# A change to a kernel

A Trainium2 kernel in raw Bass. Each change is traced through the code before it is run; then its result is given, and at the end why.

## The inputs

The reference program's inputs, by name, type and shape:

~~~text
L0_attn_x: float32 [4, 1024, 256]
L0_attn_wq: float32 [256, 256]
L0_attn_bq: float32 [256]
L0_attn_wk: float32 [256, 256]
L0_attn_bk: float32 [256]
L0_attn_wv: float32 [256, 256]
L0_attn_bv: float32 [256]
L0_attn_wo: float32 [256, 256]
L0_attn_bo: float32 [256]
L0_ffn_wqkv: float32 [2, 256, 1536]
L0_ffn_q_scale: float32 [2, 64]
L0_ffn_k_scale: float32 [2, 64]
L0_ffn_wo: float32 [2, 512, 256]
L0_ffn_ln_g: float32 [2, 256]
L0_ffn_ln_b: float32 [2, 256]
L0_ffn_w1: float32 [2, 256, 1364]
L0_ffn_b1: float32 [2, 1364]
L0_ffn_w2: float32 [2, 682, 256]
L0_ffn_b2: float32 [2, 256]
~~~

## The kernel

This version passes the check below. Parts that the changes do not touch are left out, as marked.

~~~python
import concourse.bass as bass
import numpy as np
from concourse import mybir
from contextlib import ExitStack
F32 = mybir.dt.float32
BF16 = mybir.dt.bfloat16
ALU = mybir.AluOpType
ACT = mybir.ActivationFunctionType
AX = mybir.AxisListType
P = 128
B, T, D = 4, 1024, 256
KD = D // P
NT = T // P
CH = 512
NC = T // CH
TC = CH // P
H1, HD1 = 16, 16
HG = 4
NG = H1 // HG
GF = HG * HD1
VW = 32
TERMS = ((0, 0), (0, 1), (0, 2), (1, 0), (1, 1), (2, 0))
STK = len(TERMS) * HD1
# ... lines 24 to 30 left out
    def __init__(self, sem, per, credit=0):
        self.sem, self.per, self.credit = sem, per, credit
    def of(self, iteration, item):
        return iteration * self.per + (item + 1 + self.credit)
def wait_apart(eng, passed, sem, value):
    eng.wait_ge(sem, value)
    eng.sem_inc(passed, 1)
def prepare(nc, x_all, ident, neg_half, passed, a):
    with ExitStack() as ctx:
        sb = lambda name, shape, dt=F32: ctx.enter_context(nc.sbuf_tensor(name, shape, dt))
        ps = lambda name, shape: ctx.enter_context(nc.psum_tensor(name, shape, F32))
        sem = lambda name: ctx.enter_context(nc.semaphore(name))
# ... lines 43 to 56 left out
        turned = [ps(f"turned{i}", [P, CH]) for i in range(2)]
        v_ps = [ps(f"v_ps{i}", [P, CH]) for i in range(2)]
        qk_ps = [ps(f"qk_ps{i}", [P, CH]) for i in range(2)]
# ... lines 60 to 83 left out
        def _(sp):
# ... lines 85 to 105 left out
            for b in range(B):
                for t in range(NT):
                    sp.wait_ge(v_copied.sem, v_copied.of(b, t))
                    sp.dma_start(a["v_scratch"][b * NG:(b + 1) * NG, :, t, :].rearrange("g p n -> p g n"),
                                 v_out[:, t % 2].rearrange("p (g h) w -> p g (h w)", g=NG)).then_inc(v_stored[t % 2], 16)
                    if t % 4 == 3:
                        if t == 3 and b + 2 < B:
                            load_x(b + 2)
                        for m in range(2 * KD):
# ... lines 115 to 117 left out
                            for half in range(2):
                                g = b * NG + (m % KD) * 2 + half
                                sp.dma_start(a["qk_scratch"][m // KD, g, :, :, c0:c0 + CH].rearrange("s f t -> f s t"),
                                             parts[half * GF:(half + 1) * GF, i % 4]).then_inc(parts_stored[i % 4], 16)
# ... lines 122 to 126 left out
        def _(dve):
# ... lines 128 to 178 left out
        def _(pool):
# ... lines 180 to 188 left out
                    pool.wait_ge(mid_ready.sem, mid_ready.of(b, i))
                    pool.tensor_tensor(parts[:, i % 4, 2, :], rest[:, i % 2, :], parts[:, i % 4, 1, :],
                                       ALU.subtract).then_inc(low_ready.sem, 1)
                for i in range(NI):
                    pool.wait_ge(high_ready.sem, high_ready.of(b, i))
                    pool.wait_ge(low_ready.sem, low_ready.of(b, i - 2))
                    pool.tensor_tensor(rest[:, i % 2, :], full[:, i % 2, :], parts[:, i % 4, 0, :],
                                       ALU.subtract).then_inc(rest_ready.sem, 1)
                    if i % 4 >= 1:
                        low(i - 1)
                    if i % 4 == 3:
                        low(i)
        @block.scalar
        def _(act):
            act.sem_inc(xn_t_ready.sem, xn_t_ready.credit)
            act.sem_inc(full_ready.sem, full_ready.credit)
            act.wait_ge(scaled_bias, 1)
            with act.Fori(0, B) as b:
                def copy_turned(t):
                    act.wait_ge(turned_ready.sem, turned_ready.of(b, t))
                    act.wait_ge(qk_ready.sem, qk_ready.of(b, (t // TC + 1) * 2 * KD - 1 - NI))
                    act.copy(xn_t[:, :, t * P:(t + 1) * P],
                             turned[t % 2][:, 0:D].rearrange("p (k t) -> p k t", k=KD)).then_inc(xn_t_ready.sem, 1)
                def copy_qk(i):
                    m = i % (2 * KD)
                    act.wait_ge(qk_ready.sem, qk_ready.of(b, i))
                    act.wait_ge(rest_ready.sem, rest_ready.of(b, i - 2))
                    act.activation(full[:, i % 2, :], qk_ps[i % 2][:, :], ACT.Identity, bias=b_qk[:, m:m + 1],
                                   scale=HD1 ** -0.5 if m < KD else 1.0).then_inc(full_ready.sem, 1)
                for c in range(NC):
                    for t in range(c * TC, (c + 1) * TC):
                        copy_turned(t)
                    for i in range(c * 2 * KD, (c + 1) * 2 * KD):
                        copy_qk(i)
        @block.tensor
        def _(pe):
            pe.sem_inc(turned_ready.sem, turned_ready.credit)
            pe.sem_inc(v_ready.sem, v_ready.credit)
            pe.sem_inc(qk_ready.sem, qk_ready.credit)
            pe.wait_ge(weights_in, 96)
            with pe.Fori(0, B) as b:
                def turn(t):
                    pe.wait_ge(xn_ready.sem, xn_ready.of(b, t))
                    pe.wait_ge(xn_t_ready.sem, xn_t_ready.of(b, t - 2))
                    for k in range(KD):
                        mm = pe.transpose(turned[t % 2][:, k * P:(k + 1) * P], xn[:, t % 2, k * P:(k + 1) * P], ident[:, :])
                    mm.then_inc(turned_ready.sem, 1)
                def project_v(t):
                    pe.wait_ge(xn_t_ready.sem, xn_t_ready.of(b, t))
                    pe.wait_ge(v_copied.sem, v_copied.of(b, t - 2))
                    for k in range(KD):
                        mm = pe.matmul(v_ps[t % 2][:, 0:D], xn_t[:, k, t * P:(t + 1) * P], w_v[:, k, :],
                                       start=k == 0, stop=k == KD - 1)
                    mm.then_inc(v_ready.sem, 1)
                def project_qk(c, m):
                    i = c * 2 * KD + m
                    pe.wait_ge(full_ready.sem, full_ready.of(b, i - 2))
                    for k in range(KD):
                        mm = pe.matmul(qk_ps[i % 2][:, :], w_qk[:, k, m * P:(m + 1) * P], xn_t[:, k, c * CH:(c + 1) * CH],
                                       start=k == 0, stop=k == KD - 1)
                    mm.then_inc(qk_ready.sem, 1)
                for c in range(NC):
                    turn(c * TC)
                    for t in range(c * TC + 1, (c + 1) * TC):
                        turn(t)
                        project_v(t - 1)
                    project_v((c + 1) * TC - 1)
                    for m in range(2 * KD):
                        project_qk(c, m)
SETS = [(c, kt) for c in range(NC) for kt in range((c + 1) * TC)]
NS = len(SETS)
DIAGONAL = [n for n, (c, kt) in enumerate(SETS) if kt >= c * TC]
def first_query(c, kt):
    return max(0, kt - c * TC) * P
PIECES = [(qt, k0, min(CH, (qt + 1) * P - k0)) for qt in range(NT) for k0 in range(0, (qt + 1) * P, CH)]
# ... lines 264 to 271 stand in the diff
        ps = lambda name: ctx.enter_context(nc.psum_tensor(name, [P, CH], F32))
        sem = lambda name: ctx.enter_context(nc.semaphore(name))
# ... lines 274 to 301 stand in the diff
        att_ready = count("att_ready", NC, 1)
        att_stored = [sem(f"att_stored{c}") for c in range(NC)]
        stack_in = [sem(f"stack_in{s}") for s in range(SLOTS)]
        shift_ones = sem("shift_ones")
        LOAD = 16 * (2 * len(TERMS) + 1)
        block = ctx.enter_context(nc.Block())
        def groups(eng, group, first):
            first((0, 0))
            group((0, 0), None, (0, 1))
            with eng.Fori(0, B - 1) as r:
                for s in range(1, SLOTS + 1):
                    at = lambda s: (r + s // SLOTS, s % SLOTS)
# ... lines 314 to 319 stand in the diff
        def _(sp):
            for c in range(NC):
                sp.sem_inc(att_stored[c], 16)
            def load(g):
                slot = g % SLOTS
                if g >= SLOTS:
                    sp.wait_ge(pv_done.sem, when(pv_done, (g // SLOTS - 1, slot), NS, NS - 1))
                for r, (qp, kp) in enumerate(TERMS):
                    for stack, which, part in ((q_stack, 0, qp), (k_stack, 1, kp)):
                        sp.dma_start(stack[r * HD1:(r + 1) * HD1, slot, :, :],
                                     a["qk_scratch"][which, g, part].rearrange("(h d) t -> d h t", d=HD1))\
                            .then_inc(stack_in[slot], 16)
                sp.dma_start(v_sb[:, slot], a["v_scratch"][g]).then_inc(stack_in[slot], 16)
            def store(g, c):
# ... lines 334 to 346 stand in the diff
        def _(pe):
            for c in (pv_done, shift_ready):
                pe.sem_inc(c.sem, c.credit)
# ... lines 350 to 384 stand in the diff
                q0 = first_query(c, kt)
                pe.wait_ge(exp_done.sem, when(exp_done, group, NS * HG, n * HG + HG - 1))
                if n in DIAGONAL:
                    pe.wait_ge(masked.sem, when(masked, group, len(DIAGONAL), DIAGONAL.index(n)))
                if kt == 0:
# ... lines 390 to 468 stand in the diff
        @block.vector
# ... lines 470 to 493 stand in the diff
                dve.wait_ge(ot_ready.sem, when(ot_ready, group, NC, c))
                dve.reciprocal(inv_sum[:, c], ot[:, :, :, HD1]).then_inc(summed.sem, 1)
                dve.wait_ge(summed.sem, when(summed, group, NC, c))
                dve.wait_ge(att_stored[c], (group[0] * SLOTS + group[1]) * 16 + 16)
                dve.tensor_tensor(att[:, c], ot[:, :, :, 0:HD1],
# ... lines 499 to 514 stand in the diff
            groups(dve, group_work, first)
        @block.gpsimd
        def _(pool):
            pool.memset(k_stack[STK:STK + SHIFT, :, :, :], 1.0).then_inc(shift_ones, 1)
            def group_work(group, previous, following):
# ... lines 520 to 526 stand in the diff
def project_causal(nc, x_all, ident, neg_half, passed, a):
    with ExitStack() as ctx:
        sb = lambda name, shape, dt=F32: ctx.enter_context(nc.sbuf_tensor(name, shape, dt))
        ps = lambda name: ctx.enter_context(nc.psum_tensor(name, [P, CH], F32))
        sem = lambda name: ctx.enter_context(nc.semaphore(name))
        count = lambda name, credit=0, per=NT: Count(sem(name), per, credit)
        w_o = sb("w_o", [P, KD, D])
        b_o = sb("b_o", [P, D])
        att = sb("att_in", [P, 4, NG, GF])
        att_t = sb("att_t", [P, 2, KD, P])
        x_bias = sb("x_bias", [P, 2, D])
        x1 = sb("x1", [P, 4, D])
        stats = sb("stats1", [P, 2, 6])
        mean_var = sb("mean_var1", [P, 4, 2])
        var_eps = sb("var_eps1", [P, 2])
        rstd = sb("rstd1", [P, 4])
        xn = sb("xn1", [P, 2, D])
        xn_t = sb("xn1_t", [P, NC, KD, CH])
        at_ps = [ps(f"at_ps{i}") for i in range(2)]
        y_ps = [ps(f"y_ps{i}") for i in range(2)]
        xt_ps = [ps(f"xt_ps{i}") for i in range(2)]
        weights_in = sem("w_o_in")
        att_in = [sem(f"att_in{i}") for i in range(4)]
        at_ready = count("at_ready", 4)
        att_t_ready = count("att_t_ready", 2)
        y_ready = count("y_ready", 2)
        x_bias_ready = count("x_bias_ready")
        x1_ready = count("x1_ready", 2)
        counted = count("counted1")
        averaged = count("averaged1")
        var_ready = count("var_ready1")
        rstd_ready = count("rstd_ready1")
        xn_ready = count("xn1_ready", 4)
        xt_ready = count("xt_ready", 2)
        xt_copied = count("xt_copied", 2)
        x1_stored = [sem(f"x1_stored{i}") for i in range(4)]
        xt_stored = [sem(f"xt_stored{i}") for i in range(NC)]
        block = ctx.enter_context(nc.Block())
        @block.sync
        def _(sp):
            sp.dma_start(w_o[:, :, :], a["wo"].rearrange("(k p) n -> p k n", p=P)).then_inc(weights_in, 16)
            sp.dma_start(b_o[:, :], a["bo"].partition_broadcast(P)).then_inc(weights_in, 16)
            for s in x1_stored + xt_stored:
                sp.sem_inc(s, 16)
            def load(i):
                b, t = i // NT, i % NT
                sp.wait_ge(at_ready.sem, at_ready.of(b, t - 4))
                sp.dma_start(att[:, t % 4], a["att_scratch"][b * NG:(b + 1) * NG, t * P:(t + 1) * P, :]
                             .rearrange("g p n -> p g n")).then_inc(att_in[t % 4], 16)
            for i in range(4):
                load(i)
            for i in range(B * NT):
                b, t = i // NT, i % NT
                sp.wait_ge(x1_ready.sem, x1_ready.of(b, t))
                sp.dma_start(a["x1_scratch"][b, t * P:(t + 1) * P, :], x1[:, t % 4]).then_inc(x1_stored[t % 4], 16)
                if i + 4 < B * NT:
                    load(i + 4)
                if t % TC == TC - 1:
                    c = t // TC
                    sp.wait_ge(xt_copied.sem, xt_copied.of(b, t))
                    sp.dma_start(a["xt_scratch"][b, :, :, c * CH:(c + 1) * CH].rearrange("k p t -> p k t"),
                                 xn_t[:, c]).then_inc(xt_stored[c], 16)
            for s in x1_stored:
                sp.wait_ge(s, 16 * (B * NT // 4 + 1))
            for s in xt_stored:
                sp.wait_ge(s, 16 * (B + 1))
        @block.tensor
        def _(pe):
            for c in (at_ready, y_ready, xt_ready):
                pe.sem_inc(c.sem, c.credit)
            pe.wait_ge(weights_in, 32)
            with pe.Fori(0, B) as b:
                def turn_att(t):
                    pe.wait_ge(att_in[t % 4], b * (16 * NT // 4) + 16 * (t // 4 + 1))
                    pe.wait_ge(att_t_ready.sem, att_t_ready.of(b, t - 2))
# ... lines 602 to 625 left out
        def _(act):
            for c in (att_t_ready, xt_copied):
                act.sem_inc(c.sem, c.credit)
            with act.Fori(0, B) as b:
                for s in range(NT + 3):
                    if s < NT:
                        act.wait_ge(at_ready.sem, at_ready.of(b, s))
                        act.wait_ge(y_ready.sem, y_ready.of(b, s - 2))
                        act.copy(att_t[:, s % 2], at_ps[s % 2][:, 0:D].rearrange("p (k t) -> p k t", k=KD))\
                           .then_inc(att_t_ready.sem, 1)
                    if s >= 3:
# ... lines 637 to 640 left out
                        act.copy(xn_t[:, c, :, (t % TC) * P:(t % TC + 1) * P],
                                 xt_ps[t % 2][:, 0:D].rearrange("p (k t) -> p k t", k=KD)).then_inc(xt_copied.sem, 1)
        @block.gpsimd
        def _(pool):
# ... lines 645 to 661 left out
        def _(dve):
# ... lines 663 to 685 left out
PAIRS = H2 // 2
PW = 2 * WIN
WPC = CH // WIN
UNITS = NT * PAIRS
GROUPS = UNITS // 2
# ... lines 691 to 697 left out
def layers(nc, ident, neg_half, passed, a):
    with ExitStack() as ctx:
        sb = lambda name, shape, dt=F32: ctx.enter_context(nc.sbuf_tensor(name, shape, dt))
        sem = lambda name: ctx.enter_context(nc.semaphore(name))
        count = lambda name, per, credit=0: Count(sem(name), per, credit)
        qkv_ps = ctx.enter_context(nc.psum_tensor("qkv_ps", [P, 3 * CH], F32))
        turn_ps, s0, s1, pt_ps, o_ps = [ctx.enter_context(nc.psum_tensor(n, [P, CH], F32))
                                        for n in ("turn_ps2", "s2_ps0", "s2_ps1", "pt_ps2", "o_ps2")]
        q_ps, v_ps, s_ps = qkv_ps[:, 0:2 * CH], qkv_ps[:, 2 * CH:3 * CH], (s0, s1)
        pair = ((s0, s1), (pt_ps, o_ps))
# ... lines 708 to 732 left out
        negmax = sb("negmax2", [P, 4, 2])
# ... lines 734 to 766 left out
        s_ready = count("s_ready2", UNITS, 8)
        s_masked = count("s_masked", 2 * UNITS, 4)
        exp_done = count("exp_done2", 2 * UNITS)
# ... lines 770 to 773 left out
        pv_done = count("pv_done2", GROUPS, 2)
        o_copied = count("o_copied2", NT, 1)
# ... lines 776 to 793 left out
        def _(sp):
            def load_qkv_weights(l):
                dmas = [(w_qkv[:, :, :], a["wqkv"][l].rearrange("(k p) n -> p k n", p=P))]
                half = HD2 // 2
                for j, name in ((0, "q_scale"), (2, "k_scale")):
                    dmas += [(head_scale[:, j, :], a[name][l].partition_broadcast(P)),
                             (head_scale[:, j + 1, 0:half], a[name][l, half:HD2].partition_broadcast(P)),
                             (head_scale[:, j + 1, half:HD2], a[name][l, 0:half].partition_broadcast(P))]
# ... lines 802 to 860 left out
        def _(pe):
            for c in (v_ready, turned, s_ready, pt_ready, pv_done, wo_ready):
                pe.sem_inc(c.sem, c.credit)
            pe.wait_ge(pads, 3)
            def project(it, w, part):
                if w == 0 and part == 0:
                    pe.wait_ge(qkv_go.sem, qkv_go.of(it, 0))
                if part < 2:
# ... lines 869 to 871 left out
                for k in range(KD):
                    mm = pe.matmul(qkv_ps[:, part * CH:(part + 1) * CH], x_in[:, k, w * P:(w + 1) * P],
                                   w_qkv[:, k, part * INNER:(part + 1) * INNER], start=k == 0, stop=k == KD - 1)
                if part == 1:
                    mm.then_inc(q_ready.sem, 1)
                if part == 2:
# ... lines 878 to 885 left out
            def attention(it):
                def scores(u):
# ... lines 888 to 892 left out
                    k0 = max(0, w - 1) * P
                    for h in range(2):
                        p, side = place(u, h)
                        r = slice(side * HD2, (side + 1) * HD2)
                        mm = pe.matmul(s_ps[u % 2][:, (h + 1) * PW - ((w + 1) * P - k0):(h + 1) * PW],
                                       q_t[r, w % 2, p, :], k_t[r, p, k0:(w + 1) * P], start=True, stop=True)
                    mm.then_inc(s_ready.sem, 1)
                def turn_probs(u):
# ... lines 901 to 905 left out
                    for h in range(2):
                        for kt in range(0 if w else 1, 2):
                            mm = pe.transpose(pt_ps[:, (h * 2 + kt) * P:(h * 2 + kt + 1) * P],
                                              p_sb[:, u % 4, h, kt * P:(kt + 1) * P], ident[:, :])
                    mm.then_inc(pt_ready.sem, 1)
                def values(g):
# ... lines 912 to 914 left out
                    if 2 * g % PAIRS == 0:
                        pe.wait_ge(o_copied.sem, o_copied.of(it, w - 1))
                    for h in range(2):
                        for kt in range(0 if w else 1, 2):
                            for u in (2 * g, 2 * g + 1):
                                p, side = place(u, h)
                                head = 2 * p + side
                                mm = pe.matmul(o_ps[side * HD2:(side + 1) * HD2, p * P:(p + 1) * P],
                                               v_sb[:, w - 1 + kt, head * HD2:(head + 1) * HD2],
                                               p_t[:, u % 4, h, kt, :], start=kt == (0 if w else 1), stop=kt == 1,
                                               tile_position=(0, side * HD2))
                    mm.then_inc(pv_done.sem, 1)
# ... lines 927 to 938 left out
            def feed_forward(it, more):
                def project_out(c, m):
# ... lines 941 to 945 left out
                    pe.wait_ge(o_copied.sem, o_copied.of(it, (c + 1) * WPC - 1))
# ... lines 947 to 965 left out
                def up(c, j):
# ... lines 967 to 970 left out
                    elif i == HT:
                        pe.wait_ge(hidden_ready.sem, hidden_ready.of(it, i - 1))
                    elif i == HT + 1:
                        pe.wait_ge(out_ready.sem, out_ready.of(it, KD - 1))
                    elif i > 1:
                        pe.wait_ge(hidden_ready.sem, hidden_ready.of(it, i - 2))
                    rows = P if j < HT - 1 else HL
                    for part in range(2):
                        f0 = part * HID + j * P
                        for k in range(KD):
                            mm = pe.matmul(up_pair(c, j)[part][0:rows, :], w_up[:, k, f0:f0 + rows], hn_t[:, c, k, :],
# ... lines 982 to 999 left out
                if more:
                    for part in range(3):
                        project(it + 1, 0, part)
                for j in range(2, HT):
                    up(0, j)
                if more:
                    for part in range(3):
                        project(it + 1, 1, part)
# ... lines 1008 to 1013 left out
                if more:
                    turn(it + 1, 0, 1)
                    for part in range(3):
                        project(it + 1, 2, part)
# ... lines 1018 to 1021 left out
            for w in range(AHEAD):
                for part in range(3):
                    project(0, w, part)
# ... lines 1025 to 1033 left out
        def _(act):
            for c in (squared, v_copied, turn_copied, pt_copied, o_copied):
# ... lines 1036 to 1040 left out
            def copy_v(it, w):
                act.wait_ge(v_ready.sem, v_ready.of(it, w))
                act.copy(v_sb[:, w, :], v_ps).then_inc(v_copied.sem, 1)
            def copy_turned(it, w, j):
                act.wait_ge(turned.sem, turned.of(it, 2 * w + j))
                if j == 0:
                    act.wait_ge(s_ready.sem, s_ready.of(it, (w - 1) * PAIRS - 1))
                dst = q_t[:, w % 2, :, :] if j == 0 else k_t[:, :, w * P:(w + 1) * P]
                act.copy(dst, turn_ps[:, :].rearrange("p (h t) -> p h t", h=PAIRS)).then_inc(turn_copied.sem, 1)
            def attention(it):
                def exponentials(u):
                    k0 = 0 if u // PAIRS else WIN
                    for h in range(2):
                        act.wait_ge(s_masked.sem, s_masked.of(it, 2 * u + h))
                        act.activation(p_sb[:, u % 4, h, k0:PW], p_sb[:, u % 4, h, k0:PW], ACT.Exp, scale=-1.0,
                                       bias=negmax[:, u % 4, h:h + 1],
                                       accum_out=total[:, u % 4, h:h + 1]).then_inc(exp_done.sem, 1)
                def copy_probs(u):
                    k0 = 0 if u // PAIRS else 1
                    act.wait_ge(pt_ready.sem, pt_ready.of(it, u))
                    act.wait_ge(pv_done.sem, pv_done.of(it, u // 2 - 2))
                    act.copy(p_t[:, u % 4, :, k0:2, :],
                             pt_ps[:, :].rearrange("p (h k t) -> p h k t", h=2, k=2)[:, :, k0:2, :])\
                       .then_inc(pt_copied.sem, 1)
                def copy_output(w):
                    act.wait_ge(pv_done.sem, pv_done.of(it, (w + 1) * PAIRS // 2 - 1))
                    if w == 0:
                        act.wait_ge(wo_ready.sem, wo_ready.of(it, -1))
                    act.copy(o_t[:, :, w * P:(w + 1) * P], o_ps[:, :].rearrange("p (h t) -> p h t", h=PAIRS))\
                       .then_inc(o_copied.sem, 1)
                for u in range(UNITS + 3):
# ... lines 1072 to 1074 left out
                    if u < UNITS:
                        exponentials(u)
# ... lines 1077 to 1131 left out
        def _(pool):
# ... lines 1133 to 1178 left out
            def feed_forward(it, more):
                for c in range(NC):
                    t = slice(c * TC, (c + 1) * TC)
# ... lines 1182 to 1194 left out
        def _(dve):
# ... lines 1196 to 1199 left out
            def sums(it, w):
                dve.wait_ge(squared.sem, squared.of(it, w))
                dve.wait_ge(clamped.sem, clamped.of(it, w - 1))
                dve.tensor_reduce(sum_sq[:, 0, :], heads(squares[:, :]), AX.X, ALU.add).then_inc(summed.sem, 1)
# ... lines 1204 to 1209 left out
            def times_sin(it, w):
# ... lines 1211 to 1214 left out
                half = HD2 // 2
                for j in range(2):
                    src = heads(qn[:, j * INNER:(j + 1) * INNER])
                    dst = heads(rot_s[:, j * INNER:(j + 1) * INNER])
                    for to in range(2):
                        o, i = slice(to * half, (to + 1) * half), slice((1 - to) * half, (2 - to) * half)
                        dve.tensor_tensor(dst[:, :, o], src[:, :, i], turn_by[:, w, 2 * j + 1, o].unsqueeze(1)
                                          .to_broadcast([P, H2, half]), ALU.mult).then_inc(sin_ready.sem, 1)
            def attention(it):
                def mask_scores(u):
                    k0 = 0 if u // PAIRS else WIN
                    for h in range(2):
                        if h == 0:
                            wait_apart(dve, passed, s_ready.sem, s_ready.of(it, u))
                            wait_apart(dve, passed, pt_ready.sem, pt_ready.of(it, u - 4))
                        dve.tensor_tensor_reduce(p_sb[:, u % 4, h, k0:PW], s_ps[u % 2][:, h * PW + k0:(h + 1) * PW],
                                                 band[:, k0:PW], 1.0, BIG, ALU.add, ALU.min,
                                                 negmax[:, u % 4, h:h + 1]).then_inc(s_masked.sem, 1)
                def invert_sums(u):
                    dve.wait_ge(exp_done.sem, exp_done.of(it, 2 * u + 1))
                    dve.reciprocal(inv_total[:, u % 4, :], total[:, u % 4, :]).then_inc(inv_sum.sem, 1)
                def scale_probs(u):
                    k0 = 0 if u // PAIRS else WIN
                    wait_apart(dve, passed, inv_sum.sem, inv_sum.of(it, u))
                    for h in range(2):
                        dve.tensor_scalar(p_sb[:, u % 4, h, k0:PW], p_sb[:, u % 4, h, k0:PW],
# ... lines 1241 to 1254 left out
            def feed_forward(it, more):
                def residual(c, m):
# ... lines 1257 to 1259 left out
                    s = slice(m + c * CH, m + (c + 1) * CH)
# ... lines 1261 to 1283 left out
                def output(c, m):
                    dve.wait_ge(down_ready.sem, down_ready.of(it, c * KD + m))
                    dve.wait_ge(out_stored[m], it * (16 * NC) + 16 * (c + 1))
                    s = slice(m + c * CH, m + (c + 1) * CH)
# ... lines 1288 to 1328 left out
def finish(nc, ident, a):
    with ExitStack() as ctx:
        sb = lambda name, shape, dt=F32: ctx.enter_context(nc.sbuf_tensor(name, shape, dt))
        sem = lambda name: ctx.enter_context(nc.semaphore(name))
# ... lines 1333 to 1342 left out
        def _(sp):
            for s in stored:
                sp.sem_inc(s, 16)
            def load(i):
                b, c = i // NC, i % NC
                if b:
                    sp.wait_ge(added.sem, added.of(b - 1, (c + 1) * TC - 1))
                sp.dma_start(y_t[:, c], a["xt_scratch"][b, :, :, c * CH:(c + 1) * CH].rearrange("k p t -> p k t"))\
                    .then_inc(loaded[c], 16)
                sp.dma_start(x1[:, c], a["x1_scratch"][b, c * CH:(c + 1) * CH, :].rearrange("(t p) d -> p t d", p=P))\
                    .then_inc(loaded[c], 16)
            for i in range(NC):
                load(i)
            for i in range(B * NC):
# ... lines 1357 to 1360 left out
                if i + NC < B * NC:
                    load(i + NC)
# ... lines 1363 to 1365 left out
        def _(pe):
# ... lines 1367 to 1377 left out
        def _(dve):
# ... lines 1379 to 1387 left out
def build(nc, a):
    with ExitStack() as ctx:
        sb = lambda name, shape, dt=F32: ctx.enter_context(nc.sbuf_tensor(name, shape, dt))
        ident = sb("ident", [P, P])
        ident_b = sb("ident_b", [P, P], BF16)
        causal_b = sb("causal_b", [P, P], BF16)
# ... lines 1394 to 1397 left out
        with nc.Block() as block:
            @block.gpsimd
            def _(pool):
                pool.memset(ident[:, :], 0.0).then_inc(zeroed, 1)
                pool.memset(ident_b[:, :], 0.0).then_inc(zeroed, 1)
                pool.memset(causal_b[:, :], 0.0).then_inc(zeroed, 1)
                pool.memset(neg_half[:, :], -0.5).then_inc(zeroed, 1)
                pool.wait_ge(zeroed, 4)
                for m in (ident, ident_b):
                    pool.affine_select(out=m[:, :], in_=m[:, :], compare_op=ALU.not_equal, fill=1.0, base=0,
                                       pattern=[[-1, P]], channel_multiplier=1).then_inc(drawn, 1)
                pool.affine_select(out=causal_b[:, :], in_=causal_b[:, :], compare_op=ALU.is_ge, fill=-1e30, base=0,
                                   pattern=[[-1, P]], channel_multiplier=1).then_inc(drawn, 1)
                pool.wait_ge(drawn, 3)
        with nc.sbuf_tensor("x_all", [P, B * NT, D], F32) as x_all:
            prepare(nc, x_all, ident, neg_half, passed, a)
            causal_attention(nc, ident, ident_b, causal_b, passed, a)
# ... lines 1415 to 1417 left out
def rotary_tables():
    f = np.float32
    half = np.arange(0, HD2, 2, dtype=f)
    inv_freq = (f(1.0) / f(10000.0) ** (half / f(HD2))).astype(f)
    t = np.arange(T, dtype=f)
    angle = t[:, None] * inv_freq[None, :]
    base = ((half + f(0.4 * HD2)) / f(1.4 * HD2)).astype(f)
# ... lines 1425 to 1435 left out
def kernel(**inputs):
# ... lines 1437 to 1440 left out
    arrays = {short: np.ascontiguousarray(inputs[name]) for short, name in _NAMES.items()}
    arrays["rotary"] = rotary_tables()
    a = {n: nc.dram_tensor(f"in_{n}", list(x.shape), mybir.dt.from_np(x.dtype), kind="ExternalInput").ap()
         for n, x in arrays.items()}
    scratch = {"v_scratch": ([B * NG, P, NT, HG * VW], F32), "qk_scratch": ([2, B * NG, 3, GF, T], BF16),
               "att_scratch": ([B * NG, T, GF], F32), "x1_scratch": ([B, T, D], F32), "xt_scratch": ([B, KD, P, T], F32)}
    for n, (shape, dt) in scratch.items():
# ... lines 1448 to 1450 left out
    r = run_bass_kernel_spmd(nc, [{f"in_{n}": x for n, x in arrays.items()}], core_ids=[0])
    return r.results[0]["out"]
~~~

## The check

Each version is built for the chip and then run in the instruction-level simulator with its race detector on. The run must end, and the outputs must be finite and agree with the reference within bounds. A version can fail by a data race, a semaphore race, a deadlock, NaN or inf, wrong values, a read of memory that it has not written, or a refusal by the build. The simulator fills memory that was never written with NaN and refuses most reads of bytes that still belong to an earlier tile.

## Change 1, to the kernel above

~~~diff
--- before.py
+++ after.py
@@ -264,8 +264,24 @@
 NP = len(PIECES)
 SHIFT = 2
 SLOTS = 4
-PIECES_AT = [5] * 8 + [4] * 2 + [0] * 2
-SHIFT_AT = {4: 0, 6: 1, 9: 2, 11: 3}
+HALF = HG // 2
+SR = SHIFT * HALF * NT
+def beside():
+    columns = [CH - first_query(*SETS[n]) for n in range(NS) for h in range(HG)]
+    pieces, shift, taken, upto, i = [], {}, 0, 0, 0
+    for at, cols in enumerate(columns):
+        upto += cols * 1.14
+        first = i
+        while i < NP * HG and taken < upto:
+            taken += PIECES[i % NP][2]
+            i += 1
+            if i == NP * HALF:
+                shift[at + 6] = 0
+            if i == NP * HG:
+                shift[min(at + 5, NS * HG - 1)] = 1
+        pieces.append(i - first)
+    return pieces, shift
+PIECES_AT, SHIFT_AT = beside()
 def causal_attention(nc, ident, ident_b, causal_b, passed, a):
     with ExitStack() as ctx:
         sb = lambda name, shape, dt=F32: ctx.enter_context(nc.sbuf_tensor(name, shape, dt))
@@ -274,28 +290,31 @@
         q_stack = sb("q_stack", [P, SLOTS, HG, T], BF16)
         k_stack = sb("k_stack", [P, SLOTS, HG, T], BF16)
         v_sb = sb("v_sb", [P, SLOTS, NT, HG * VW])
-        probs = sb("probs", [P, 2, HG, CH])
+        probs = sb("probs", [P, 3, HG, CH])
         piece_negmax = sb("piece_negmax", [P, HG, NP])
         negmax = sb("negmax", [P, HG, NT])
-        negmax_parts = sb("negmax_parts", [P, HG, NT, SHIFT], BF16)
+        negmax_parts = sb("negmax_parts", [P, 2, SHIFT, HALF, NT], BF16)
+        shift_sb = sb("shift_sb", [SR, 2, P], BF16)
         o_sb = sb("o_sb", [P, NC, CH])
         inv_sum = sb("inv_sum", [P, NC, TC, HG])
         att = sb("att", [P, NC, TC, HG, HD1])
         st_ps = [ps(f"st_ps{i}") for i in range(3)]
-        s_ps = [ps(f"s_ps{i}") for i in range(2)]
-        o_ps, ot_ps, shift_ps = ps("o_ps"), ps("ot_ps"), ps("shift_ps")
+        s_ps = [ps(f"s_ps{i}") for i in range(3)]
+        o_ps, ot_ps = ps("o_ps"), ps("ot_ps")
+        shift_ps = ot_ps
         def count(name, items, credit=0):
             return Count(sem(name), SLOTS * items, credit)
         st_ready = count("st_ready", NS * HG)
         exp_done = count("exp_done", NS * HG, 8)
         masked = count("masked", len(DIAGONAL))
-        pv_done = count("pv_done", NS, 2)
+        pv_done = count("pv_done", NS, 3)
         s_ready = count("s_ready", NP * HG)
-        piece_done = count("piece_done", NP * HG, 2)
-        joined = count("joined", 2 * HG)
-        parts_done = count("parts_done", 2 * HG)
-        shift_ready = count("shift_ready", HG * NC, HG * NC)
-        shift_done = count("shift_done", HG * NC, 1)
+        piece_done = count("piece_done", NP * HG, 3)
+        joined = count("joined", 2 * 2)
+        parts_done = count("parts_done", 2 * 2)
+        shift_ready = count("shift_ready", 2, 2)
+        shift_copied = count("shift_copied", 2)
+        shift_in = [sem(f"shift_in{i}") for i in range(2)]
         o_copied = count("o_copied", NC, 1)
         ot_ready = count("ot_ready", NC)
         summed = count("summed", NC)
@@ -314,6 +333,8 @@
                     group(at(s), at(s - 1), at(s + 1))
             for s in range(1, SLOTS):
                 group((B - 1, s), (B - 1, s - 1), (B - 1, s + 1) if s + 1 < SLOTS else None)
+        def shift_there(eng, group, half):
+            eng.wait_ge(shift_in[half], (group[0] * SLOTS + group[1]) * (16 * SHIFT) + 16 * SHIFT)
         def when(count, group, items, i):
             return count.of(group[0], group[1] * items + i)
         @block.sync
@@ -334,13 +355,26 @@
                 sp.wait_ge(att_ready.sem, when(att_ready, (g // SLOTS, g % SLOTS), NC, c))
                 sp.dma_start(a["att_scratch"][g, c * CH:(c + 1) * CH, :].rearrange("(t p) n -> p t n", p=P),
                              att[:, c].rearrange("p t h d -> p t (h d)")).then_inc(att_stored[c], 16)
+            def spread_shift(g, half):
+                sp.wait_ge(shift_copied.sem, when(shift_copied, (g // SLOTS, g % SLOTS), 2, half))
+                for part in range(SHIFT):
+                    sp.dma_start(q_stack[STK + part:STK + part + 1, g % SLOTS, half * HALF:(half + 1) * HALF, :],
+                                 shift_sb[part * HALF * NT:(part + 1) * HALF * NT, half, :]).then_inc(shift_in[half], 16)
             for g in range(SLOTS):
                 load(g)
+            spread_shift(0, 0)
+            spread_shift(0, 1)
             for g in range(B * NG):
+                if g >= 1:
+                    store(g - 1, 1)
+                    if g - 1 + SLOTS < B * NG:
+                        load(g - 1 + SLOTS)
+                if g + 1 < B * NG:
+                    spread_shift(g + 1, 0)
                 store(g, 0)
-                if g + SLOTS < B * NG:
-                    load(g + SLOTS)
-                store(g, 1)
+                if g + 1 < B * NG:
+                    spread_shift(g + 1, 1)
+            store(B * NG - 1, 1)
             for c in range(NC):
                 sp.wait_ge(att_stored[c], 16 * (B * NG + 1))
         @block.tensor
@@ -350,35 +384,29 @@
             pe.wait_ge(shift_ones, 1)
             def loaded(group):
                 pe.wait_ge(stack_in[group[1]], group[0] * LOAD + LOAD)
-            def score_pieces(group, items):
-                r, slot = group
-                for i in items:
-                    h, (qt, k0, kw) = i // NP, PIECES[i % NP]
-                    pe.wait_ge(piece_done.sem, when(piece_done, group, NP * HG, i - 2))
-                    last = k0 + kw == (qt + 1) * P
-                    mm = pe.matmul(s_ps[i % 2][:, 0:kw], q_stack[0:STK, slot, h, qt * P:(qt + 1) * P],
-                                   k_stack[0:STK, slot, h, k0:k0 + kw], start=True, stop=not last)
-                    if last:
-                        mm = pe.matmul(s_ps[i % 2][:, kw - P:kw], ident_b[:, :], causal_b[:, :], start=False, stop=True)
-                    mm.then_inc(s_ready.sem, 1)
-            def shift_rows(group, h, c):
-                pe.wait_ge(parts_done.sem, when(parts_done, group, 2 * HG, 2 * h + 1))
-                pe.wait_ge(shift_done.sem, when(shift_done, group, HG * NC, h * NC + c - 1))
-                for j in range(TC):
-                    mm = pe.matmul(shift_ps[STK:STK + SHIFT, j * P:(j + 1) * P], negmax_parts[:, h, c * TC + j, :],
-                                   ident_b[:, :], start=True, stop=True, tile_position=(0, STK))
-                mm.then_inc(shift_ready.sem, 1)
-            def shifted_scores(group, n):
-                r, slot = group
+            def score_piece(group, i):
+                slot, h, (qt, k0, kw) = group[1], i // NP, PIECES[i % NP]
+                pe.wait_ge(piece_done.sem, when(piece_done, group, NP * HG, i - 3))
+                last = k0 + kw == (qt + 1) * P
+                mm = pe.matmul(s_ps[i % 3][:, 0:kw], q_stack[0:STK, slot, h, qt * P:(qt + 1) * P],
+                               k_stack[0:STK, slot, h, k0:k0 + kw], start=True, stop=not last)
+                if last:
+                    mm = pe.matmul(s_ps[i % 3][:, kw - P:kw], ident_b[:, :], causal_b[:, :], start=False, stop=True)
+                mm.then_inc(s_ready.sem, 1)
+            def shift_rows(group, half):
+                pe.wait_ge(parts_done.sem, when(parts_done, group, 2 * 2, 2 * half + 1))
+                pe.matmul(shift_ps[0:SR, 0:P], negmax_parts[:, half].rearrange("p s h t -> p (s h t)"), ident_b[:, :],
+                          start=True, stop=True).then_inc(shift_ready.sem, 1)
+            def shifted_score(group, i):
+                slot, n, h = group[1], i // HG, i % HG
                 c, kt = SETS[n]
                 q0 = first_query(c, kt)
-                for h in range(HG):
-                    i = n * HG + h
-                    pe.wait_ge(exp_done.sem, when(exp_done, group, NS * HG, i - 3))
-                    pe.wait_ge(shift_done.sem, when(shift_done, group, HG * NC, h * NC + c))
-                    pe.matmul(st_ps[i % 3][:, q0:CH], k_stack[0:STK + SHIFT, slot, h, kt * P:(kt + 1) * P],
-                              q_stack[0:STK + SHIFT, slot, h, c * CH + q0:(c + 1) * CH],
-                              start=True, stop=True).then_inc(st_ready.sem, 1)
+                if n == 0 and h % HALF == 0:
+                    shift_there(pe, group, h // HALF)
+                pe.wait_ge(exp_done.sem, when(exp_done, group, NS * HG, i - 3))
+                pe.matmul(st_ps[i % 3][:, q0:CH], k_stack[0:STK + SHIFT, slot, h, kt * P:(kt + 1) * P],
+                          q_stack[0:STK + SHIFT, slot, h, c * CH + q0:(c + 1) * CH],
+                          start=True, stop=True).then_inc(st_ready.sem, 1)
             def add_values(group, n):
                 r, slot = group
                 c, kt = SETS[n]
@@ -390,79 +418,81 @@
                     pe.wait_ge(o_copied.sem, when(o_copied, group, NC, c - 1))
                 for h in range(HG):
                     mm = pe.matmul(o_ps[h * VW:(h + 1) * VW, q0:CH], v_sb[:, slot, kt, h * VW:(h + 1) * VW],
-                                   probs[:, n % 2, h, q0:CH], start=kt == 0, stop=kt == (c + 1) * TC - 1,
+                                   probs[:, n % 3, h, q0:CH], start=kt == 0, stop=kt == (c + 1) * TC - 1,
                                    tile_position=(0, h * VW))
                 mm.then_inc(pv_done.sem, 1)
             def turn_output(group, c):
                 pe.wait_ge(o_copied.sem, when(o_copied, group, NC, c))
-                pe.wait_ge(att_ready.sem, when(att_ready, group, NC, c - 1))
                 for j in range(TC):
                     mm = pe.transpose(ot_ps[:, j * P:(j + 1) * P], o_sb[:, c, j * P:(j + 1) * P], ident[:, :])
                 mm.then_inc(ot_ready.sem, 1)
             def first(group):
                 loaded(group)
-                score_pieces(group, range(NP * HG))
-                for h in range(HG):
-                    for c in range(NC):
-                        shift_rows(group, h, c)
+                for i in range(NP * HG):
+                    score_piece(group, i)
+                shift_rows(group, 0)
+                pe.wait_ge(shift_copied.sem, when(shift_copied, group, 2, 0))
+                shift_rows(group, 1)
             def group_work(group, previous, following):
                 if following:
                     loaded(following)
-                i = 0
-                for n in range(NS):
-                    shifted_scores(group, n)
+                piece = 0
+                for i in range(NS * HG):
+                    n = i // HG
+                    shifted_score(group, i)
                     if following:
-                        if n in SHIFT_AT:
-                            shift_rows(following, SHIFT_AT[n], 0)
-                        score_pieces(following, range(i, i + PIECES_AT[n]))
-                        i += PIECES_AT[n]
-                    if n >= 1:
-                        add_values(group, n - 1)
-                    elif previous:
-                        add_values(previous, NS - 1)
-                    if n == 2 and previous:
-                        turn_output(previous, 1)
-                    if n == 7:
-                        turn_output(group, 0)
-                    if following and n in SHIFT_AT:
-                        shift_rows(following, SHIFT_AT[n], 1)
+                        for _ in range(PIECES_AT[i]):
+                            score_piece(following, piece)
+                            piece += 1
+                        if i in SHIFT_AT:
+                            pe.wait_ge(att_ready.sem, when(att_ready, group, NC, SHIFT_AT[i] - 1))
+                            shift_rows(following, SHIFT_AT[i])
+                    if i % HG == HG - 1:
+                        if n >= 1:
+                            add_values(group, n - 1)
+                        elif previous:
+                            add_values(previous, NS - 1)
+                        if n == 2 and previous:
+                            pe.wait_ge(shift_copied.sem, when(shift_copied, group, 2, 1))
+                            turn_output(previous, 1)
+                        if n == 7:
+                            if following:
+                                pe.wait_ge(shift_copied.sem, when(shift_copied, following, 2, 0))
+                            turn_output(group, 0)
                 if not following:
                     add_values(group, NS - 1)
+                    pe.wait_ge(att_ready.sem, when(att_ready, group, NC, 0))
                     turn_output(group, 1)
             groups(pe, group_work, first)
         @block.scalar
         def _(act):
-            for c in (exp_done, shift_done, o_copied):
+            for c in (exp_done, o_copied):
                 act.sem_inc(c.sem, c.credit)
-            def copy_shift(group, h, c):
-                act.wait_ge(shift_ready.sem, when(shift_ready, group, HG * NC, h * NC + c))
-                act.copy(q_stack[STK:STK + SHIFT, group[1], h, c * CH:(c + 1) * CH],
-                         shift_ps[STK:STK + SHIFT, :]).then_inc(shift_done.sem, 1)
-            def exponentials(group, n):
-                c, kt = SETS[n]
-                q0 = first_query(c, kt)
-                act.wait_ge(pv_done.sem, when(pv_done, group, NS, n - 2))
-                for h in range(HG):
-                    i = n * HG + h
-                    act.wait_ge(st_ready.sem, when(st_ready, group, NS * HG, i))
-                    act.activation(probs[:, n % 2, h, q0:CH], st_ps[i % 3][:, q0:CH], ACT.Exp).then_inc(exp_done.sem, 1)
+            def copy_shift(group, half):
+                act.wait_ge(shift_ready.sem, when(shift_ready, group, 2, half))
+                act.copy(shift_sb[:, half, :], shift_ps[0:SR, 0:P]).then_inc(shift_copied.sem, 1)
+            def exponential(group, i):
+                n, h = i // HG, i % HG
+                q0 = first_query(*SETS[n])
+                if h == 0:
+                    act.wait_ge(pv_done.sem, when(pv_done, group, NS, n - 3))
+                act.wait_ge(st_ready.sem, when(st_ready, group, NS * HG, i))
+                act.activation(probs[:, n % 3, h, q0:CH], st_ps[i % 3][:, q0:CH], ACT.Exp).then_inc(exp_done.sem, 1)
             def copy_output(group, c):
                 act.wait_ge(pv_done.sem, when(pv_done, group, NS, (NS if c else TC) - 1))
                 act.copy(o_sb[:, c, :], o_ps[:, :]).then_inc(o_copied.sem, 1)
             def first(group):
-                for h in range(HG):
-                    for c in range(NC):
-                        copy_shift(group, h, c)
+                copy_shift(group, 0)
+                copy_shift(group, 1)
             def group_work(group, previous, following):
-                for n in range(NS):
-                    if n == 1 and previous:
+                for i in range(NS * HG):
+                    if i == HG + 1 and previous:
                         copy_output(previous, 1)
-                    if n == 5:
+                    if i == 5 * HG + 1:
                         copy_output(group, 0)
-                    exponentials(group, n)
-                    if following and n in SHIFT_AT:
-                        copy_shift(following, SHIFT_AT[n], 0)
-                        copy_shift(following, SHIFT_AT[n], 1)
+                    exponential(group, i)
+                    if following and i in SHIFT_AT:
+                        copy_shift(following, SHIFT_AT[i])
                 if not following:
                     copy_output(group, 1)
             groups(act, group_work, first)
@@ -470,24 +500,24 @@
         def _(dve):
             for c in (piece_done, att_ready):
                 dve.sem_inc(c.sem, c.credit)
-            def reduce_pieces(group, items):
-                for i in items:
-                    h, (qt, k0, kw) = i // NP, PIECES[i % NP]
-                    dve.wait_ge(s_ready.sem, when(s_ready, group, NP * HG, i))
-                    dve.tensor_reduce(piece_negmax[:, h, i % NP:i % NP + 1], s_ps[i % 2][:, 0:kw], AX.X, ALU.max,
-                                      negate=True).then_inc(piece_done.sem, 1)
-                    if i % NP == NP - 1:
-                        join(group, h)
-            def join(group, h):
-                dve.wait_ge(piece_done.sem, when(piece_done, group, NP * HG, (h + 1) * NP - 1))
+            def reduce_piece(group, i):
+                h, (qt, k0, kw) = i // NP, PIECES[i % NP]
+                dve.wait_ge(s_ready.sem, when(s_ready, group, NP * HG, i))
+                dve.tensor_reduce(piece_negmax[:, h, i % NP:i % NP + 1], s_ps[i % 3][:, 0:kw], AX.X, ALU.max,
+                                  negate=True).then_inc(piece_done.sem, 1)
+                if (i + 1) % (NP * HALF) == 0:
+                    join(group, h // HALF)
+            def join(group, half):
+                h = slice(half * HALF, (half + 1) * HALF)
+                dve.wait_ge(piece_done.sem, when(piece_done, group, NP * HG, (half + 1) * HALF * NP - 1))
                 dve.tensor_copy(negmax[:, h, 0:TC], piece_negmax[:, h, 0:TC]).then_inc(joined.sem, 1)
                 dve.tensor_tensor(negmax[:, h, TC:NT], piece_negmax[:, h, TC:NP:2], piece_negmax[:, h, TC + 1:NP:2],
                                   ALU.min).then_inc(joined.sem, 1)
-                dve.wait_ge(joined.sem, when(joined, group, 2 * HG, 2 * h + 1))
-                dve.wait_ge(shift_ready.sem, when(shift_ready, group, HG * NC, h * NC + NC - 1 - HG * NC))
-                dve.tensor_copy(negmax_parts[:, h, :, 0], negmax[:, h, :]).then_inc(parts_done.sem, 1)
-                dve.wait_ge(parts_done.sem, when(parts_done, group, 2 * HG, 2 * h))
-                dve.tensor_tensor(negmax_parts[:, h, :, 1], negmax[:, h, :], negmax_parts[:, h, :, 0],
+                dve.wait_ge(joined.sem, when(joined, group, 2 * 2, 2 * half + 1))
+                dve.wait_ge(shift_ready.sem, when(shift_ready, group, 2, half - 2))
+                dve.tensor_copy(negmax_parts[:, half, 0], negmax[:, h, :]).then_inc(parts_done.sem, 1)
+                dve.wait_ge(parts_done.sem, when(parts_done, group, 2 * 2, 2 * half))
+                dve.tensor_tensor(negmax_parts[:, half, 1], negmax[:, h, :], negmax_parts[:, half, 0],
                                   ALU.subtract).then_inc(parts_done.sem, 1)
             def normalise(group, c):
                 ot = ot_ps[:, :].rearrange("p (t h w) -> p t h w", t=TC, h=HG)
@@ -499,16 +529,18 @@
                                   inv_sum[:, c].unsqueeze(3).to_broadcast([P, TC, HG, HD1]),
                                   ALU.mult).then_inc(att_ready.sem, 1)
             def first(group):
-                reduce_pieces(group, range(NP * HG))
+                for i in range(NP * HG):
+                    reduce_piece(group, i)
             def group_work(group, previous, following):
-                i = 0
-                for n in range(NS):
+                piece = 0
+                for i in range(NS * HG):
                     if following:
-                        reduce_pieces(following, range(i, i + PIECES_AT[n]))
-                        i += PIECES_AT[n]
-                    if n == 2 and previous:
+                        for _ in range(PIECES_AT[i]):
+                            reduce_piece(following, piece)
+                            piece += 1
+                    if i == 2 * HG + HG - 1 and previous:
                         normalise(previous, 1)
-                    if n == 7:
+                    if i == 7 * HG + HG - 1:
                         normalise(group, 0)
                 if not following:
                     normalise(group, 1)
@@ -520,7 +552,7 @@
                 for n in DIAGONAL:
                     q0 = first_query(*SETS[n])
                     wait_apart(pool, passed, exp_done.sem, when(exp_done, group, NS * HG, n * HG + HG - 1))
-                    diagonal = probs[:, n % 2, :, q0:q0 + P]
+                    diagonal = probs[:, n % 3, :, q0:q0 + P]
                     pool.affine_select(out=diagonal, in_=diagonal, compare_op=ALU.is_ge, fill=0.0, base=0,
                                        pattern=[[0, HG], [1, P]], channel_multiplier=-1).then_inc(masked.sem, 1)
             groups(pool, group_work, lambda group: None)
~~~

### Trace

1. Hunks in order.
- Constants: `beside()` builds `PIECES_AT` (48 entries) and `SHIFT_AT`; `SR`=32.
- Buffers: `probs` has 3 sets, `negmax_parts` is [P,2,2,2,8], `shift_sb` is new, `s_ps` has 3 banks, and `shift_ps = ot_ps`. Counts: `pv_done` and `piece_done` credit 3, `joined`, `parts_done` and `shift_ready` per half, `shift_copied`, `shift_in[2]`.
- `shift_there` waits on `shift_in`.
- sync: `spread_shift` is added and the loads and stores are reordered.
- PE: one piece or score per step, one matmul per half for the shift, and the `att_ready` wait leaves `turn_output`.
- add_values uses `n % 3`; new `first` and `group_work`.
- ACT: `copy_shift`, `exponential`, copies of o at steps 5 and 21.
- DVE: joins per half, normalise at steps 11 and 31.
- Pool: `n % 3`.

2. Schedule. Score columns per head are 512,384,256,128,512×5,384,256,128 = 4608, and 18432 over four heads. Piece widths per head also sum to 4608. Piece 24 is taken once `upto` exceeds 8704: at step 20 the columns are 7680, times 1.14 = 8755. So `shift[26]=0`. Piece 48 needs more than 17920: at step 36, 15744×1.14 = 17948, so `shift[41]=1`. All 48 pieces are placed, and the two shift steps are 26 and 41.

3. Space and banks. st 3 + s 3 + o + ot = 8 banks, exactly full. In SBUF q_stack 32 KiB, k_stack 32, v_sb 16, probs 24, x_all 32 and small ones stay well below 208 KiB.

4. Shift operands. lhsT is `negmax_parts[:, half]` as [128,32] bf16 and the moving operand is `ident_b`, so the output is [32,128] in partitions 0 to 31, one bank. ACT copies 32 rows from PSUM to SBUF, which is legal. The DMA for a part takes 16 rows × 128 = 2048 elements into one row of 2 heads × 1024. Row order is (h t), matching h, t·128+p. The shapes [1,2,1024] and [16,128] differ while the counts agree; the Trainium skill does not say whether the builder objects, and no printed line settles it.

5. Is `shift_sb[:, half]` overwritten while the DMA of group g reads it? PE passes `shift_there(pe, group, ...)` at n=0 with threshold 32·(g+1), the full count of both DMAs. It issues `shift_rows(following, half)` later, and ACT waits `shift_ready`. Ordered. The next increments of `shift_in` come only after that wait as well, so the count of 32 cannot be met early.

6. Are q_stack's shift rows safe? `load(g+3)` waits `pv_done` of group g-1, item 11, which PE issues after all 48 of that group's scores. `spread_shift` for that slot comes later on SP. PE completes matmuls in program order, so the old reads are finished.

7. Rotation of three. 48 and 12 are multiples of 3, so slots continue across groups. Exp at n waits `pv_done` n-3; piece i waits `piece_done` i-3 with credit 3; score i waits exp i-3. Each reuse is covered. Pool's affine_select follows the set's fourth exp, and the values matmul waits `masked`.

8. Deadlock, middle group g. PE step 3 issues values(g-1,11). ACT copies o before step 5. PE step 7 has needed only exp 4, then values(0) waits `o_copied`, available. PE step 19 issues values(3), ACT copies before exp 21, and PE step 23 needs exp 20 and that copy. PE step 26 needs parts of half 0, whose pieces finished at step 20, and `att_ready` of g-1, c=1, normalised at DVE step 11. Step 41 needs `att_ready` of (g,0), normalised at DVE step 31. SP runs store(g-1,1), load(g+3), spread(g+1,0), store(g,0), spread(g+1,1), the same order as production. No cycle appears.

9. DVE reuse. Does the next `tensor_copy` into `negmax` collide with the subtract that reads it? `shift_rows` waits `parts_done` item 1, later pieces follow on PE, and DVE waits `s_ready` of them. Closed. `negmax_parts` is closed by `shift_ready` at half-2.

10. The shared bank `ot_ps`, normal group:
- step 11 `turn_output(previous, 1)` waits `shift_copied` of (group,1).
- step 26 `shift_rows(following,0)` waits `att_ready` of index -1, so normalise(previous,1) has read.
- step 31 `turn_output(group,0)` waits `shift_copied` of (following,0).
- step 41 waits `att_ready` of (group,0).

For group 0 the start credit meets the -1 wait, and the half 1 copy was ordered through SP and `shift_there`. All uses alternate correctly while `following` exists.

11. Last group, (3,3), called as `group((B - 1, s), (B - 1, s - 1), ... None)`. The removed line was `pe.wait_ge(att_ready.sem, when(att_ready, group, NC, c - 1))`. Its replacement at step 26 lies under `if following:`, so it does not run. At step 31 the code enters `turn_output(group, 0)`, where the `shift_copied` wait is also conditional, and only `o_copied` of (3,3),0 is waited. It writes all 512 columns of `ot_ps`. The preceding user is `turn_output(previous,1)` at step 11, read on DVE by `normalise(previous,1)`: `reciprocal(... ot ...)` and the `tensor_tensor` on `ot`.

12. Does some other path bring DVE's completion to PE between steps 11 and 31? PE waits on `exp_done` (ACT), `masked` (Pool) and `o_copied` (ACT). ACT waits on `pv_done` and `st_ready`, both from PE. Pool waits on `exp_done`. No piece is scored, so no `piece_done` wait runs. `shift_there` is passed at n=0, before step 11. SP waits for `att_ready` in store(14,1), but PE waits on nothing that SP does afterwards. No path exists. The next `att_ready` wait, for (group,0), stands after this write, before `turn_output(group, 1)`.

13. Effect. In time, about 20 score steps separate the two, so values would normally still be right, yet PE's write and DVE's read of one PSUM bank are unordered. The Trainium skill's PSUM page asks for semaphore guarding by bank and quadrant between engines. Only a detector that judges by elapsed time would miss it.

14. Weighing. Arithmetic, rotation and progress hold up. The one fault found is the missing wait in the final group: transposes into `ot_ps` against DVE's reads, absent from the ordering on every schedule. The differing DMA shapes stay a small doubt. The forecast is a data race on `ot_ps`.

Verdict before the run: it fails with a data race (chance of passing: 12 in 100).

### Result

The version failed with a data race.

~~~text
PsumBankConflict: PSUM bank conflict (core 0): PE WRITE(ot_ps) and the earlier DVE READ(ot_ps) both use PSUM bank 7, partitions 0-31, and nothing orders them: the earlier instruction is DVE instruction #1150 and engine PE is only synchronized with DVE instructions through #1148.
Prior Instruction I-11058 : DVE TensorTensor wait:S[att_stored1]>=240 out=[dt.float32@att_set+256:[[512, 128], [1, 256]]] in=[dt.float32@ot_ps_set:[[512, 128], [32, 16], [1, 16]], dt.float32@inv_sum_set+16:[[32, 128], [1, 16], [0, 16]]] op=AluOpType.mult  update:S[att_ready]++1
Current Instruction I-6668 :  PE Matmult wait:S[o_copied]>=32 out=[dt.float32@ot_ps_set:[[512, 128], [1, 128]]] in=[dt.float32@ident_set:[[128, 128], [1, 128]], dt.float32@o_sb_set:[[1024, 128], [1, 128]]] start_tensor_calc=True stop_tensor_calc=True is_transpose=True tile_size=(128, 128) tile_position=(0, 0) 
~~~

## Trying a fix

Steps 11 and 12 found it: I-6668, whose `o_copied` >= 32 is (3,3), c=0, overwrites `ot_ps` while DVE #1150, the multiply of `normalise(previous, 1)`, is unordered; PE knows DVE only through #1148. The branch without `following` needs `att_ready` at index -1; other `ot_ps` uses are guarded.

~~~diff
--- before.py
+++ after.py
@@ -459,4 +459,6 @@
                             if following:
                                 pe.wait_ge(shift_copied.sem, when(shift_copied, following, 2, 0))
+                            else:
+                                pe.wait_ge(att_ready.sem, when(att_ready, group, NC, -1))
                             turn_output(group, 0)
                 if not following:
~~~

The new wait asks `att_ready` for 24 + 5 + 1 + 1 = 31, reached only when the multiply of (3,2), c=1, completes. That multiply needs `ot_ready` from step 11 and an earlier store, so no cycle forms. The increment to 32 follows the transposes behind this wait, so it cannot race the count. Space is unchanged. The remaining risk is a fault in the last turn or in a later phase, or wrong values; it looks small. Chance of passing: 91 in 100.

The patched version passed the check.

The run confirms that the added wait closes the reported conflict and that no further fault shows in the last turn or the later phases; the patched version was not run on a chip. The patch cures the fault: PE's write now follows DVE's multiply in the last group. It gives up only the overlap of those two there, keeps the rest of the change, and no other printed place needs mending.

## Why change 1 failed

The rule is the message's "nothing orders them", backed by the Trainium skill's PSUM page: guard by bank and quadrant, because the chip does not arbitrate and an overlap gives `PSUM_COLLISION` and wrong data. Before the change, the `att_ready` wait inside `turn_output` ran in every group. A chip is exposed too. The gap of 20 score steps makes overlap unlikely, but PE waits for nothing of DVE's there, so nothing orders the two (not run).

The trace in hindsight. The forecast was right, by the right cause. Steps 11 and 12 decided it, and both hold. Step 1's "one piece or score per step" is wrong as worded: each step issues one score and `PIECES_AT[i]` pieces, three of them at step 0. The pass of the patched version settles the doubt in step 4: the builder accepts the DMA with differing shapes. It also shows no second fault that the check reports. No step rested on a left-out line.

To carry over. When an unconditional wait guarding a shared PSUM bank is replaced by waits placed at a bank's new users, trace the first and last groups, where a user of the bank is skipped, and confirm that the earlier reader is still waited for.
